# A change to a kernel

A Trainium2 kernel in raw Bass for eight cores. Each change is traced through the code before it is run; then its result is given, and at the end why.

## The inputs

From the reference program:

~~~python
kernel_name = 'mk_recurrent_d2_jaxref_r8_0ba7a1'
~~~

The reference program's inputs, by name, type and shape, before any split over the cores:

~~~text
L0_attn_x: float32 [4, 256, 512]
L0_attn_wq: float32 [512, 512]
L0_attn_wk: float32 [512, 512]
L0_attn_wv: float32 [512, 512]
L0_attn_wo: float32 [512, 512]
L0_ffn_gate_w: float32 [8, 512]
L0_ffn_gate_b: float32 [8]
L0_ffn_expert_w: float32 [8, 512, 512]
L0_ffn_expert_b: float32 [8, 512]
L1_attn_w_qkv: float32 [768, 512]
L1_attn_b_qkv: float32 [768]
L1_attn_w_dense: float32 [512, 512]
L1_attn_b_dense: float32 [512]
L1_ffn_router_w: float32 [4, 512]
L1_ffn_A: float32 [4, 16, 512]
L1_ffn_B: float32 [4, 512, 16]
~~~

## The kernel

This version passes the check below. Parts that the changes do not touch are left out, as marked.

~~~python
from collections import namedtuple
from contextlib import ExitStack
import numpy as np
import concourse.bass as bass
from concourse import mybir
from concourse.alu_op_type import AluOpType as ALU
F32 = mybir.dt.float32
F16 = mybir.dt.float16
BF16 = mybir.dt.bfloat16
U32 = mybir.dt.uint32
ACT = mybir.ActivationFunctionType
AX = mybir.AxisListType
CORES = 8
BATCH, SEQ, C = 4, 256, 512
P = 128
TILES = SEQ // P
CH = C // P
QT = (TILES, 1)
HEADS, HD = 32, 16
KV_HEADS = 8
GROUP = 4
PAIRS = GROUP // 2
GROUPS = HEADS // GROUP
BLK = 64
MAXROW = 3 * HD
FLAG = MAXROW + 2
BIG = 32768.0
VW = 2 * HD + 1
EXPERTS = 8
RANK, LORA = 16, 4
LORA_SCALE = 16.0 / RANK ** 0.5
EPS = 1e-5
NEG = -1e30
STEPS = 3 * CH
FIRST = 5
XS, WS = 16.0, 128.0
OUT = 1.0 / (XS * WS)
W_QKV0, W_QKV1 = 1536, 768
LATE = W_QKV0 // 512
ROUTER_AT = EXPERTS
A_AT = EXPERTS + LORA
W_SMALL = A_AT + LORA * RANK
SLOTS = 6
SLOT = 1024
ROPE0, COS1, SIN1, IOTA, SHUT, GATE_B, IDENT = 0, 6, 38, 70, 78, 79, 87
W_CONST = IDENT + P
B_EXP, B_O, B_Q, B_KV = 0, 32, 64, 96
Turn = namedtuple("Turn", "layer group n")
def build(nc, a):
    ctx = ExitStack()
    with ctx:
        def sb(name, shape, dt=F32):
            return ctx.enter_context(nc.sbuf_tensor(name, shape, dt))
        def ps(name, shape, dt=F32):
            return ctx.enter_context(nc.psum_tensor(name, shape, dt))
        w_qkv0 = sb("w_qkv0", [P, 2, CH, W_QKV0], F16)
# ... lines 57 to 62 left out
        bias = sb("bias", [P, 2, 512], F16)
        slots = sb("slots", [P, SLOTS, SLOT])
        const = sb("const", [P, W_CONST])
# ... lines 66 to 71 left out
        ones = sb("ones", [P, P], F16)
# ... lines 73 to 76 left out
        xn = sb("xn", [P, TILES, C])
# ... lines 78 to 81 left out
        mv = sb("mv", [P, TILES, 2])
        var_eps = sb("var_eps", [P, TILES])
        rstd = sb("rstd", [P, TILES])
        xT = sb("xT", [P, 2, CH, SEQ], F16)
# ... lines 86 to 91 left out
        kT = [sb(f"kT{i}", [P, PAIRS, 2, SEQ], F16) for i in range(2)]
        kT1 = w_exp[:, :, :, 0:512].rearrange("p a c (r n) -> p (a c) r n", r=2)
        qT1 = w_exp[:, :, :, 512:1024].rearrange("p a c (j n) -> p (a c) j n", j=PAIRS)[:, :, :, 0:P]
        qmT = sb("qmT", [P, PAIRS, SEQ], F16)
        p32 = sb("p32", [P, 4 * 512])
        rot, cosx = p32, p32[:, W_QKV1:2 * W_QKV1]
        p_hi = [sb(f"p_hi{i}", [P, 3 * 512], F16) for i in range(2)]
        p_lo = sb("p_lo", [P, 3 * 512], F16)
        recip = sb("recip", [P, TILES, GROUP])
        attn = [sb(f"attn{l}", [P, QT[l], P]) for l in range(2)]
        logits = [sb(f"logits{l}", [P, QT[l], 8]) for l in range(2)]
        top = [sb(f"top{l}", [P, QT[l], 8]) for l in range(2)]
        top_at = [sb(f"top_at{l}", [P, QT[l], 8], U32) for l in range(2)]
        top_f = [sb(f"top_f{l}", [P, QT[l], 2]) for l in range(2)]
# ... lines 106 to 117 left out
        psBW = ps("psBW", [P, 4, 512])
        psB, psW = psBW[:, 0:3, :], psBW[:, 3, :]
        psS = ps("psS", [P, 2, 512])
        psT = ps("psT", [P, 512])
        psO = ps("psO", [P, 512])
        tT = psT[:, :].bitcast(F16)
        o_ps = psO[:, 0:TILES * GROUP * (HD + 1)].rearrange("p (t h v) -> p t h v", t=TILES, h=GROUP)
        both = """x_in xn bn mv var rstd xt_ps xt_hi xt_lo proj small rope v_hi v_lo qk_hi qk_again qk_lo cleared logits top top_at top_f
            attn at_ps at_hi at_lo out th gated weighed"""
        one = """const x_out w_hi w_lo ones made masks rot cosx swap flags
            mid_raw chosen chosen_T chosenT ffn_bias ffn_in expert mixed resid
            t1 q_t k_t s_ps s_max t2 qm_t st p32 p_hi p_lo p_lo_rest pv recip
            r_bias r_exp r_first r_sel r_eg r_sum r_rec r_gate mid mid_hi mid_lo mid_ps midT delta v_ps final
            queries1 keys1 q_in k_in off_diag"""
        names = one.split() + [n + l for n in both.split() for l in "01"] + [f"staged{i}" for i in range(SLOTS)]
        s = {n: ctx.enter_context(nc.semaphore("s_" + n)) for n in names}
        block = ctx.enter_context(nc.Block())
        pieces, until = [], {}
        def expert_at(e):
            return (w_exp, 512 * e) if e < EXPERTS - LATE else (w_qkv0, 512 * (e - EXPERTS + LATE))
        def weight(name, dst, src, at, width):
            step = SLOT // width
            for c in range(0, CH, step):
                pieces.append((dst[:, :, c:c + step, at:at + width], src[:, c:c + step, :]))
            until[name] = len(pieces)
        def small_weight(name, dst, src):
            pieces.append((dst, src))
            until[name] = len(pieces)
        for part in range(3):
# ... lines 147 to 157 left out
        N = len(pieces)
        def piece(i):
            dst, src = pieces[i]
            slot = slots[:, i % SLOTS, :]
            if len(dst.shape) == 4:
                c, w = dst.shape[2:]
                return dst, slot[:, 0:c * w].rearrange("p (c w) -> p c w", c=c)
            return dst, slot[:, 0:dst.shape[2]]
        def staged(i):
            return s[f"staged{i % SLOTS}"], 16 * (i // SLOTS + 1)
        split_by = [until["exp1"] + k for k in range(2 * GROUPS + 1)]
        class Pieces:
            count = 0
            def until(self, up_to):
                lo, self.count = self.count, max(self.count, up_to)
                return range(lo, self.count)
        def heads(x, lo, hi):
            return x[:, lo:hi].rearrange("p (h d) -> p h d", d=HD)
        def stacks(l, t, part):
            if part == 1:
                return ks0[:, t] if l == 0 else ks1[:, t]
            return qs[0][:, t] if l == 0 else qs[1][:, 0, part // 2 * HEADS // 2:(part // 2 + 1) * HEADS // 2]
        def stacked(l, part, lo, hi):
            src = heads(rot, lo, hi)
            return src.unsqueeze(2).broadcast_to([P, KV_HEADS, 2, HD]) if l == 1 and part == 1 else src
        def turns(l):
            return [Turn(l, g, GROUPS * l + g) for g in range(GROUPS)]
        PROJ1 = {(1, 0): (0, 0, 256), (1, 1): (1, 512, 640), (0, 1): (2, 640, 768), (1, 2): (3, 256, 512)}
        def number0(t, part):
            return TILES * part + t
        def done(l, t):
            return t + 1 if l == 0 else TILES - t
        def maxima_before(n):
            return 3 * min(n, GROUPS) + 2 * max(n - GROUPS, 0)
        def score_banks(l):
            return 3 if l == 0 else 2
        EXPERT_ORDER = [(e, u) for e in range(6) for u in (1, 0)] + [(6, 1), (7, 1), (6, 0), (7, 0)]
        E = [("expert", *x) for x in EXPERT_ORDER]
        W = [("weights", i) for i in range(N + 1)]
        start = [("norm0", 0), ("norm0", 1), ("turn", 0, 0), ("turn", 0, 1), ("keep_warm", 6), W[2], W[5], ("flags",), ("proj", 0, 0, 0), ("small", 0), ("choose", 0), W[6],
                 ("proj", 0, 1, 0), ("stack", 0, 0, 0), W[7], ("proj", 0, 0, 1), ("stack", 0, 1, 0), W[8], ("proj", 0, 1, 1),
                 ("stack", 0, 0, 1), W[9], ("proj", 0, 0, 2), ("stack", 0, 1, 1), ("proj", 0, 1, 2)]
        lead = [("chosen",), W[10], ("bias", 0), ("bias", 1)]
        beside0 = [[[W[until["exp1"]], E[0]], [E[1], E[2]], []]] + [[[E[2 * k + 1]], [E[2 * k + 2]], []] for k in range(1, 6)] + [[[E[13]], [], []], [[E[14]], [], []]] + [
                   [[], [E[15]], [("gate", 1)]], [[], [], [W[until["q1"]], ("out0", 1)]], [[], [], [("gate", 0)]]]
        between = [("out0_rest", 1), ("out0", 0), ("out0_rest", 0), ("keep_warm", 5), ("weigh", 1), ("resid", 1), ("var", 1), ("weigh", 0), ("norm1", 1), ("resid", 0), ("var", 0),
                   ("turn", 1, 1), ("keep_warm", 6), ("norm1", 0), ("high", until["o1"]), W[until["o1"] - 1], ("proj", 1, 1, 0), ("turn", 1, 0), ("stack", 1, 1, 0), ("proj", 1, 1, 1), ("high", N),
# ... lines 205 to 209 left out
        OFF_PE = ("high", "norm0", "flags", "norm1", "weigh", "var", "gate", "gates", "add", "weights", "stack", "resid", "choose")
        def on_pe(x):
            return x[0] not in OFF_PE
        def out0_bank(t):
            return (3, 4)[t]
        def banked(jobs, order):
            out, i = [], 0
            for x in jobs:
                if x[0] in ("out0", "out0_rest"):
                    out.append((out0_bank(x[1]), *x))
                    continue
                out.append((order[i % len(order)], *x))
                i += on_pe(x)
            return out
        def placed(these, jobs):
            out = []
            for x, (first, second, third) in zip(these, jobs):
                nxt = 2 - x.group % 2 if x.layer == 0 else 1
                rest = banked(second + third, (nxt, 0))
                out.append([banked(first, (0,)), rest[:len(second)], rest[len(second):]])
            return out + [[[], banked(second, (0,)), banked(third, (1, 2))] for _, second, third in jobs[len(these):]]
        def program(job, run0, run1):
            for x in banked(start, (0, 1, 6, 2, 3, 4, 5, 6, 0, 1)):
                job(*x)
            run0(turns(0), beside0)
            for x in banked(between, (0, 5, 0, 6, 0, 1, 2, 5, 6, 0, 5)):
                job(*x)
            run1(turns(1))
            for x in end:
                job(*x)
        def in_flight(these, jobs):
            def turn(k):
                return these[k] if 0 <= k < len(these) else None
            return turn, len(these) + 3, placed(these, jobs), banked(lead, (0, 3, 4, 5))
        K_AT = PAIRS * SEQ
        def turned_queries(l):
            w = P * QT[l]
            return tT[:, 0:PAIRS * w].rearrange("p (j n) -> p j n", j=PAIRS)
        def turned_chunk(l):
            return psT[:, K_AT // 2:K_AT // 2 + P * QT[l]]
        def queries(x, pair):
            return qT[x.group % 2][:, pair, :] if x.layer == 0 else qT1[:, x.group, pair, :]
        def keys(x, pair):
            return kT[x.group % 2][:, pair, :, :] if x.layer == 0 else kT1[:, x.group, :, :]
        def scores_place(x):
            at = 0 if x.layer == 0 else 2 * (x.group % 2)
            return psBW[:, at:at + score_banks(x.layer), :]
        def exact_place(x):
            at, w = (0, 3 * 512) if x.layer == 0 else (2 * 512 * (x.group % 2), 2 * 512)
            return p32[:, at:at + w]
        def high_place(x):
            if x.layer == 1 and x.group % 3 == 2:
                return kT[1][:].rearrange("p j r n -> p (j r n)")
            return p_hi[x.group % (2, 3)[x.layer]][:, 0:512 * score_banks(x.layer)]
        def last_in_high_place(x):
            return x.n - 1 if x.layer == 0 or x.group < 2 else x.n - 2
        def low_place(x):
            if x.layer == 0 or x.group % 2 == 0:
                return p_lo[:, 0:512 * score_banks(x.layer)]
            return kT[0][:].rearrange("p j r n -> p (j r n)")
        SHARED = (GROUPS - 2, GROUPS - 1, TILES * GROUPS - 1)
        def low_share(x):
            w = 512 * score_banks(x.layer)
            return w if x.n not in SHARED else w // 2
        def last_in_place(x):
            return x.n if x.layer == 0 else max(GROUPS, x.n - 1)
        def chunked(x):
            return x is not None and x.group % 2 == 1
        @block.sync
        def _(sp):
            for t in range(TILES):
                sp.dma_start(x0[:, t, :], a["x"][:, t, :]).then_inc(s[f"x_in{t}"], 16)
            sp.dma_start(const[:], a["const"]).then_inc(s["const"], 16)
            for i in range(N):
                if i >= SLOTS:
                    sp.wait_ge(s["w_lo"], i - SLOTS + 1)
                sp.dma_start(piece(i)[1], pieces[i][1]).then_inc(staged(i)[0], 16)
            sp.wait_ge(s["final"], 1)
            sp.dma_start(a["out"], result).then_inc(s["x_out"], 16)
            sp.wait_ge(s["x_out"], 16)
        @block.gpsimd
        def _(pool):
            pool.memset(minus_half[:], -0.5).then_inc(s["masks"], 1)
            pool.memset(mask_qk[:], 0.0).then_inc(s["masks"], 1)
            pool.memset(mask_kq[:], 0.0).then_inc(s["masks"], 1)
            pool.wait_ge(s["masks"], 3)
            pool.affine_select(out=mask_qk[:], in_=mask_qk[:], compare_op=ALU.is_ge, fill=NEG, base=0,
                               pattern=[[-1, P]], channel_multiplier=1).then_inc(s["masks"], 1)
            pool.affine_select(out=mask_kq[:], in_=mask_kq[:], compare_op=ALU.is_ge, fill=NEG, base=0,
                               pattern=[[1, P]], channel_multiplier=-1).then_inc(s["masks"], 1)
            def clear(l):
                for t in range(TILES):
                    pool.memset(ks[l][:, t, :, MAXROW:FLAG], 1.0)
                    last = pool.memset(ks[l][:, t, :, FLAG + 1:BLK], 0.0)
                for t in range(QT[l]):
                    pool.memset(qs[l][:, t, :, MAXROW:FLAG], 0.0)
                    last = pool.memset(qs[l][:, t, :, FLAG + 1:BLK], 0.0)
                last.then_inc(s[f"cleared{l}"], 1)
            def clear_keys():
                pool.wait_ge(s["expert"], TILES)
                pool.memset(w_exp[:, :, :, 0:512].bitcast(F32), 0.0).then_inc(s["off_diag"], 1)
            clear(0)
            def rms(l, lo, hi, count):
                pool.wait_ge(s[f"var{l}"], count)
                pool.tensor_tensor(rstd[:, lo:hi], var_eps[:, lo:hi], minus_half[:, lo:hi], ALU.pow).then_inc(s[f"rstd{l}"], 1)
            def job(_, kind, *at):
                if kind == "var":
                    t, = at
                    rms(1, t, t + 1, done(1, t))
                elif kind == "stack":
                    l, t, part = at
                    if l == 0:
                        m = number0(t, part)
                        lo, hi = 512 * m, 512 * (m + 1)
                    else:
                        m, lo, hi = PROJ1[t, part]
                    pool.wait_ge(s[f"qk_hi{l}"], m + 1)
                    dst, src, low = stacks(l, t, part), stacked(l, part, lo, hi), (2 if part == 1 else 1) * HD
                    pool.tensor_tensor(dst[..., low:low + HD], src, dst[..., 0:HD], ALU.subtract).then_inc(s[f"qk_lo{l}"], 1)
            def low_parts(x):
                w = low_share(x)
                pool.wait_ge(s["p32"], x.n + 1)
                if x.n:
                    pool.wait_ge(s["pv"], last_in_place(x))
                pool.tensor_tensor(low_place(x)[:, 0:w], exact_place(x)[:, 0:w], high_place(x)[:, 0:w],
                                   ALU.subtract).then_inc(s["p_lo"], 1)
            def run0(these, jobs):
                turn, count, jobs, ahead = in_flight(these, jobs)
                for k in range(count):
                    if turn(k - 1) is not None:
                        low_parts(turn(k - 1))
                    for x in sum(jobs[k], []) if k < len(jobs) else []:
                        job(*x)
                    if k == 2:
                        clear_keys()
            def run1(these):
                for x in these:
                    low_parts(x)
# ... lines 348 to 352 left out
        def _(act):
            so_far = Pieces()
            def split(up_to):
                for i in so_far.until(up_to):
                    act.wait_ge(*staged(i))
                    if i == until[f"exp{EXPERTS - LATE - 1}"]:
                        act.wait_ge(s["v_ps"], TILES)
                    dst, src = piece(i)
                    act.activation(dst[:, 0], src, ACT.Copy, scale=WS).then_inc(s["w_hi"], 1)
            def job(bank, kind, *at):
                ps = bank_of[bank]
                half = ps.bitcast(F16)
                if kind in ("weights", "high"):
                    split(*at)
                elif kind == "turn":
                    l, t = at
                    act.wait_ge(s[f"xt_ps{l}"], done(l, t))
                    act.activation(xT[:, 0, :, t * P:(t + 1) * P], ps.rearrange("p (c n) -> p c n", c=CH),
                                   ACT.Copy, scale=XS).then_inc(s[f"xt_hi{l}"], 1)
                elif kind == "proj":
                    l, t, part = at
                    if l == 0 and part < 2:
                        m = number0(t, part)
                        act.wait_ge(s["proj0"], m + 1)
                        act.wait_ge(s["const"], 16)
                        src2 = ps.rearrange("p (n two) -> p n two", two=2)
                        dst2 = rot[:, 512 * m:512 * (m + 1)].rearrange("p (n two) -> p n two", two=2)
                        act.activation(dst2[:, :, 0], src2[:, :, 1], ACT.Copy, scale=rope0[:, t, 1:2])
                        act.activation(dst2[:, :, 1], src2[:, :, 0], ACT.Copy, scale=rope0[:, t, 2:3]).then_inc(s["rot"], 1)
                    elif l == 0:
                        act.wait_ge(s["v_ps"], t + 1)
                        act.activation(vs[0][:, t, :, 0:HD], heads(ps, 0, 512), ACT.Copy, scale=OUT).then_inc(s["v_hi0"], 1)
                    elif part == 1:
                        act.wait_ge(s["proj1"], PROJ1[t, part][0] + 1)
                        act.activation(vs[1][:, t, :, 0:HD], heads(ps, 128, 256), ACT.Copy, scale=OUT).then_inc(s["v_hi1"], 1)
                elif kind == "stack":
                    l, t, part = at
# ... lines 390 to 394 left out
                    dst = stacks(l, t, part)
                    act.wait_ge(s[f"rope{l}"], m + 1)
                    act.activation(dst[..., 0:HD], stacked(l, part, lo, hi), ACT.Copy).then_inc(s[f"qk_hi{l}"], 1)
                    j = 1 if part == 1 else 2
                    act.activation(dst[..., j * HD:(j + 1) * HD], stacked(l, part, lo, hi), ACT.Copy).then_inc(s[f"qk_again{l}"], 1)
                elif kind == "chosen":
                    act.wait_ge(s["chosen_T"], 1)
# ... lines 402 to 428 left out
            def turned(x):
                act.wait_ge(s["t1"], x.n + 1)
                act.activation(qT[x.group % 2][:], turned_queries(x.layer), ACT.Copy).then_inc(s["q_t"], 1)
            def with_maxima(x):
                act.wait_ge(s["t2"], x.n + 1)
                act.activation(qmT[:, :, 0:P * QT[x.layer]], turned_queries(x.layer), ACT.Copy).then_inc(s["qm_t"], 1)
# ... lines 435 to 449 left out
            def chunk_hi(x):
                l, c = x.layer, x.group // 2
                act.wait_ge(s[f"at_ps{l}"], c + 1)
                act.activation(aT[l][:, 0, c, :], turned_chunk(l), ACT.Copy, scale=XS).then_inc(s[f"at_hi{l}"], 1)
            def run0(these, jobs):
                turn, count, jobs, ahead = in_flight(these, jobs)
                turned(these[0])
                for x in ahead:
                    job(*x)
                for k in range(count):
                    mine = jobs[k] if k < len(jobs) else [[], [], []]
                    if turn(k - 1) is not None:
                        softmax(turn(k - 1), 0)
                    if turn(k) is not None and turn(k + 1) is not None:
                        turned(turn(k + 1))
                    if turn(k - 1) is not None:
                        softmax(turn(k - 1), 1)
                    for x in mine[0]:
                        job(*x)
                    if k < GROUPS:
                        split(split_by[2 * k + 1])
                    if turn(k) is not None:
                        with_maxima(turn(k))
                    if chunked(turn(k - 3)):
                        chunk_hi(turn(k - 3))
                    for x in mine[1]:
                        job(*x)
                    if k < GROUPS:
                        split(split_by[2 * k + 2])
                    for x in mine[2]:
                        job(*x)
            def run1(these):
# ... lines 482 to 494 left out
                chunk_hi(these[GROUPS - 1])
            act.wait_ge(s["masks"], 1)
            act.activation(r_bias[:], minus_half[:, 0:1], ACT.Exp)
            program(job, run0, run1)
        @block.vector
        def _(dve):
            def wait_alone(name, value):
                dve.wait_ge(s["const"], 16)
                dve.wait_ge(s[name], value)
            so_far = Pieces()
            def split(up_to):
                for i in so_far.until(up_to):
                    dst, src = piece(i)
                    dve.wait_ge(s["w_hi"], i + 1)
                    dve.scalar_tensor_tensor(out=dst[:, 1], in0=src, scalar=WS, in1=dst[:, 0],
                                             op0=ALU.mult, op1=ALU.subtract).then_inc(s["w_lo"], 1)
            def norm_stats(l, t):
                dve.bn_stats(stats[:, t, :], x0[:, t, :]).then_inc(s[f"bn{l}"], 1)
            def norm_var(l, lo, hi, count):
                dve.wait_ge(s[f"bn{l}"], count)
                for t in range(lo, hi):
                    dve.bn_aggr(mv[:, t, :], stats[:, t, :]).then_inc(s[f"mv{l}"], 1)
                dve.wait_ge(s[f"mv{l}"], count)
                dve.tensor_scalar(var_eps[:, lo:hi], mv[:, lo:hi, 1], EPS, None, ALU.add).then_inc(s[f"var{l}"], 1)
            def norm_x(l, t):
                dve.wait_ge(s[f"rstd{l}"], done(l, t))
                dve.tensor_scalar(xn[:, t, :], x0[:, t, :], mv[:, t, 0:1], rstd[:, t:t + 1],
                                  ALU.subtract, ALU.mult).then_inc(s[f"xn{l}"], 1)
            def largest(l):
                wait_alone(f"logits{l}", QT[l])
                for t in range(QT[l]):
                    dve.max(top[l][:, t, :], logits[l][:, t, :]).then_inc(s[f"top{l}"], 1)
                wait_alone(f"top{l}", QT[l])
                for t in range(QT[l]):
                    dve.max_index(top_at[l][:, t, :], top[l][:, t, :], logits[l][:, t, :]).then_inc(s[f"top_at{l}"], 1)
                dve.wait_ge(s[f"top_at{l}"], QT[l])
                dve.tensor_copy(top_f[l][:], top_at[l][:, :, 0:2]).then_inc(s[f"top_f{l}"], 1)
            def gate_logits(ps):
                dve.wait_ge(s["small0"], 1)
                for t in range(TILES):
                    dve.scalar_tensor_tensor(out=logits[0][:, t, :], in0=ps[:, EXPERTS * t:EXPERTS * (t + 1)], scalar=OUT,
                                             in1=gate_bias, op0=ALU.mult, op1=ALU.add).then_inc(s["logits0"], 1)
            def choose():
                largest(0)
                dve.wait_ge(s["top_f0"], 1)
                for t in range(TILES):
                    dve.tensor_scalar(chosen[:, t, :], iota8, top_f[0][:, t, 0:1], None, ALU.is_equal)
                    last = dve.tensor_scalar(chosen16[:, t, :], iota8, top_f[0][:, t, 0:1], None, ALU.is_equal)
                last.then_inc(s["chosen"], 1)
            def router_logits(ps):
                dve.wait_ge(s["small1"], 1)
                dve.tensor_scalar(logits[1][:, 0, 0:LORA], ps[:, 0:LORA], OUT, None, ALU.mult).then_inc(s["logits1"], 1)
                dve.tensor_copy(mid[:], ps[:, LORA:LORA + LORA * RANK]).then_inc(s["mid_raw"], 1)
            def route():
                largest(1)
                dve.tensor_scalar(r_bias[:], top[1][:, :, 0], -1.0, None, ALU.mult).then_inc(s["r_bias"], 1)
                dve.wait_ge(s["top_f1"], 1)
                dve.tensor_scalar(r_sel[:], iota8[:, 0:LORA], top_f[1][:, 0, 0:1], None, ALU.is_equal).then_inc(s["r_first"], 1)
                dve.wait_ge(s["r_first"], 1)
                dve.scalar_tensor_tensor(out=r_sel[:], in0=iota8[:, 0:LORA], scalar=top_f[1][:, 0, 1:2], in1=r_sel[:],
                                         op0=ALU.is_equal, op1=ALU.add).then_inc(s["r_sel"], 1)
            def gates():
# ... lines 557 to 573 left out
                dve.tensor_tensor(mid16[:, 1, :], mid[:], mid16[:, 0, :], ALU.subtract).then_inc(s["mid_lo"], 1)
            def flags():
                for l in range(2):
                    n_k = (HEADS, 2 * KV_HEADS)[l]
                    dve.tensor_copy(ks[l][:, 0, :, FLAG], shut.broadcast_to([P, n_k]))
                    dve.memset(ks[l][:, 1, :, FLAG], 0.0)
                    if l == 0:
                        dve.memset(qs[l][:, 0, :, FLAG], 0.0)
                    last_ = dve.memset(qs[l][:, QT[l] - 1, :, FLAG], BIG)
                last_.then_inc(s["flags"], 1)
            def job(bank, kind, *at):
                ps = bank_of[bank]
# ... lines 586 to 593 left out
                    norm_var(1, t, t + 1, done(1, t))
                elif kind == "norm1":
                    norm_x(1, *at)
                elif kind == "turn":
                    l, t = at
                    tok = slice(t * P, (t + 1) * P)
                    dve.wait_ge(s[f"xt_hi{l}"], done(l, t))
                    dve.scalar_tensor_tensor(out=xT[:, 1, :, tok], in0=ps.rearrange("p (c n) -> p c n", c=CH), scalar=XS,
                                             in1=xT[:, 0, :, tok], op0=ALU.mult, op1=ALU.subtract).then_inc(s[f"xt_lo{l}"], 1)
                elif kind == "small":
                    (gate_logits, router_logits)[at[0]](ps)
                elif kind == "choose":
                    (choose, route)[at[0]]()
                elif kind == "gates":
                    gates()
                elif kind == "proj":
                    l, t, part = at
                    if l == 0 and part < 2:
                        m = number0(t, part)
                        dst = rot[:, 512 * m:512 * (m + 1)]
                        dve.wait_ge(s["rot"], number0(t, part) + 1)
                        dve.scalar_tensor_tensor(out=dst, in0=ps, scalar=rope0[:, t, 0:1], in1=dst,
                                                 op0=ALU.mult, op1=ALU.add).then_inc(s["rope0"], 1)
                    if l == 1:
                        n_h, half = KV_HEADS if part == 1 else HEADS // 2, HD // 2
# ... lines 619 to 624 left out
                        for lo in (0, half):
                            hi = half - lo
                            last_ = dve.tensor_tensor(dst[:, :, lo:lo + half], heads(ps, 0, w)[:, :, hi:hi + half],
                                                      sin1[:, t, lo:lo + half].unsqueeze(1).broadcast_to([P, n_h, half]), ALU.mult)
                        last_.then_inc(s["swap"], 1)
                        dve.tensor_tensor(heads(cosx, at_lo, at_hi), heads(ps, 0, w),
                                          cos1[:, t, :].unsqueeze(1).broadcast_to([P, n_h, HD]), ALU.mult).then_inc(s["cosx"], 1)
# ... lines 632 to 689 left out
            def k_turned(x):
                dve.wait_ge(s["q_t"], x.n + 1)
                dst, src = kT[x.group % 2], tT[:, K_AT:K_AT + PAIRS * SEQ].rearrange("p (j n) -> p j n", j=PAIRS)
                dve.tensor_copy(dst[0:BLK, :, 0, :], src[0:BLK])
                dve.tensor_copy(dst[BLK:P, :, 1, :], src[BLK:P]).then_inc(s["k_t"], 1)
            def maxima(x):
                at, first, q = maxima_before(x.n), GROUP * x.group, qs[x.layer]
                for j in range(score_banks(x.layer)):
                    dve.wait_ge(s["s_ps"], at + j + 1)
                    if x.layer == 0 and j == 0:
                        out, src = q[:, 0, first:first + GROUP, MAXROW], psS[:, at % 2, :].rearrange("p (h k) -> p h k", h=GROUP)
                    else:
                        pair = j - (x.layer == 0)
                        out = q[:, QT[x.layer] - 1, first + PAIRS * pair:first + PAIRS * (pair + 1), MAXROW]
                        src = psS[:, (at + j) % 2, :].rearrange("p (h k) -> p h k", h=PAIRS)
                    dve.tensor_reduce(out, src, AX.X, ALU.max, negate=True).then_inc(s["s_max"], 1)
# ... lines 706 to 719 left out
            def low_rest(x):
                lo, hi = low_share(x), 512 * score_banks(x.layer)
                dve.wait_ge(s["p32"], x.n + 1)
                dve.wait_ge(s["pv"], last_in_place(x))
                dve.tensor_tensor(low_place(x)[:, lo:hi], exact_place(x)[:, lo:hi], high_place(x)[:, lo:hi],
                                  ALU.subtract).then_inc(s["p_lo_rest"], 1)
            def chunk_lo(x):
                l, c = x.layer, x.group // 2
                dve.wait_ge(s[f"at_hi{l}"], c + 1)
                dve.scalar_tensor_tensor(out=aT[l][:, 1, c, :], in0=turned_chunk(l), scalar=XS, in1=aT[l][:, 0, c, :],
                                         op0=ALU.mult, op1=ALU.subtract).then_inc(s[f"at_lo{l}"], 1)
            def run0(these, jobs):
                turn, count, jobs, ahead = in_flight(these, jobs)
                k_turned(these[0])
                for x in ahead:
                    job(*x)
                for k in range(count):
                    mine = jobs[k] if k < len(jobs) else [[], [], []]
                    if turn(k) is not None:
                        maxima(turn(k))
                        if turn(k + 1) is not None:
                            k_turned(turn(k + 1))
                    for x in mine[0]:
                        job(*x)
                    if k == GROUPS - 1:
                        low_rest(turn(k - 1))
                    if k < GROUPS:
                        split(split_by[2 * k + 1])
                    if turn(k - 2) is not None:
                        outputs(turn(k - 2))
                    if k == GROUPS:
                        low_rest(turn(k - 1))
                    if chunked(turn(k - 3)):
                        chunk_lo(turn(k - 3))
                    for x in mine[1]:
                        job(*x)
                    if k < GROUPS:
                        split(split_by[2 * k + 2])
                    for x in mine[2]:
                        job(*x)
# ... lines 760 to 783 left out
            dve.memset(logits[1][:, :, LORA:8], NEG)
            dve.memset(ones[:], XS).then_inc(s["ones"], 1)
            for t in range(TILES):
                dve.wait_ge(s[f"x_in{t}"], 16)
                norm_stats(0, t)
                norm_var(0, t, t + 1, t + 1)
            dve.wait_ge(s["const"], 16)
            dve.tensor_copy(ident16[:], ident32)
            dve.tensor_copy(identb[:], ident32).then_inc(s["made"], 1)
            program(job, run0, run1)
        @block.tensor
        def _(pe):
            def keep_warm(out, n):
                for _ in range(n):
                    pe.matmul(out, ones[:], ones[:].unsqueeze(1).broadcast_to([P, GROUP, P]), start=True, stop=True)
            pe.wait_ge(s["ones"], 1)
            keep_warm(psO[:], 12)
            pe.wait_ge(s["made"], 1)
            pe.wait_ge(s["masks"], 5)
            def product(out, lhs, t, w, lo, start=True, part=(0, STEPS)):
                at = slice(t * P, (t + 1) * P)
                steps = [(c, i, j) for c in range(CH) for i, j in ((0, 0), (0, 1), (1, 0))]
                for c, i, j in steps[slice(*part)]:
                    last_ = pe.matmul(out, lhs[:, i, c, at], w[:, j, c, lo:lo + out.shape[1]], start=start and (c, i, j) == steps[0],
                                      stop=(c, i, j) == steps[-1])
                return last_
            def add_row(out, row, at=0):
                for j in range(2):
                    pe.matmul(out, ones[row:row + 1, :], bias[row:row + 1, j, at:at + out.shape[1]], start=j == 0, stop=False)
            def turn_q(x):
                q, g, w = qs[x.layer], x.group, QT[x.layer]
                for j in range(PAIRS):
                    for t in range(w):
                        h = GROUP * g + 2 * j
                        at = (j * w + t) * P
                        last = pe.transpose(tT[:, at:at + P], q[:, t, h:h + 2, :].rearrange("p h k -> p (h k)"), ident16[:])
                return last
            def turn_qk(x):
                g, n = x.group, x.n
                if g == 0:
                    pe.wait_ge(s["qk_lo0"], 2 * TILES)
                    pe.wait_ge(s["qk_again0"], 2 * TILES)
                    pe.wait_ge(s["cleared0"], 1)
                    pe.wait_ge(s["flags"], 1)
                if n > 1:
                    pe.wait_ge(s["qm_t"], n - 1)
# ... lines 830 to 920 left out
            def turn_chunk(x):
                l, g, _ = x
                if g > 1:
                    pe.wait_ge(s[f"at_lo{l}"], g // 2)
                pe.wait_ge(s[f"attn{l}"], g + 1)
                for t in range(QT[l]):
                    last_ = pe.transpose(turned_chunk(l)[:, t * P:(t + 1) * P], attn[l][:, t, :], ident32)
                last_.then_inc(s[f"at_ps{l}"], 1)
# ... lines 929 to 946 left out
            def free(bank):
                if bank in held:
                    pe.wait_ge(*held.pop(bank))
            def job(bank, kind, *at, lo=0, hi=STEPS):
# ... lines 951 to 958 left out
                if kind == "turn":
                    l, t = at
                    pe.wait_ge(s[f"xn{l}"], done(l, t))
                    for c in range(CH):
                        last_ = pe.transpose(ps[:, c * P:(c + 1) * P], xn[:, t, c * P:(c + 1) * P], ident32)
                    last_.then_inc(s[f"xt_ps{l}"], 1)
                elif kind == "small":
                    l, = at
                    pe.wait_ge(s["w_lo"], until["small"])
                    pe.wait_ge(s[f"xt_lo{l}"], TILES)
                    for i in range(QT[l]):
                        width = EXPERTS if l == 0 else W_SMALL - ROUTER_AT
                        last_ = product(ps[:, width * i:width * (i + 1)], xT, i + TILES - QT[l], w_small, (0, ROUTER_AT)[l])
                    last_.then_inc(s[f"small{l}"], 1)
                elif kind == "proj":
                    l, t, part = at
                    if l == 0:
                        if lo == 0:
                            pe.wait_ge(s["w_lo"], until[f"qkv0_{part}"])
                        last_ = product(ps, xT, t, w_qkv0, 512 * part, part=(lo, hi))
                        if hi == STEPS:
                            last_.then_inc(s["v_ps"] if part == 2 else s["proj0"], 1)
                    else:
                        w, row, b_at, w_at = (256, B_KV, 0, 512) if part == 1 else (256, B_Q, 128 * part, 128 * part)
                        pe.wait_ge(s["w_lo"], until["kv1" if part == 1 else "q1"])
                        pe.wait_ge(s["xt_lo1"], done(1, t))
                        add_row(ps[:, 0:w], row, b_at)
                        product(ps[:, 0:w], xT, t, w_qkv1, w_at, start=False).then_inc(s["proj1"], 1)
                elif kind == "chosen":
                    pe.wait_ge(s["chosen"], 1)
                    for t in range(TILES):
                        last_ = pe.transpose(half[0:EXPERTS, t * P:(t + 1) * P], chosen16[:, t, :], ident16[:])
                    last_.then_inc(s["chosen_T"], 1)
                elif kind == "bias":
                    t, = at
                    pe.wait_ge(s["w_lo"], until["bias"])
                    pe.wait_ge(s["chosenT"], 1)
                    for j in range(2):
                        last_ = pe.matmul(ps, chosenT[:, t * P:(t + 1) * P], bias[0:EXPERTS, j, :], start=j == 0, stop=j == 1)
                    last_.then_inc(s["ffn_bias"], 1)
                elif kind == "expert":
                    e, t = at
                    if lo == 0:
                        pe.wait_ge(s["w_lo"], until[f"exp{e}"])
                    last_ = product(ps, xT, t, *expert_at(e), part=(lo, hi))
                    if hi == STEPS:
                        last_.then_inc(s["expert"], 1)
                elif kind == "out0":
                    t, = at
                    pe.wait_ge(s["w_lo"], until["o0"])
                    pe.wait_ge(s["at_lo0"], CH - 1)
                    pe.wait_ge(s["p32"], GROUPS)
                    product(ps, aT[0], t, w_o0, 0, part=(0, STEPS - 3))
                elif kind == "out0_rest":
                    t, = at
                    pe.wait_ge(s["at_lo0"], CH)
                    product(ps, aT[0], t, w_o0, 0, part=(STEPS - 3, STEPS)).then_inc(s["out0"], 1)
                elif kind == "keep_warm":
                    keep_warm(ps, *at)
                elif kind == "queries":
# ... lines 1019 to 1022 left out
                    for j in range(HEADS // 4):
                        h = HEADS // 2 * hf + 2 * j
                        last_ = pe.transpose(half[:, j * P:(j + 1) * P], qs[1][:, 0, h:h + 2, :].rearrange("p h k -> p (h k)"), ident16[:])
                    last_.then_inc(s["queries1"], 1)
                elif kind == "keys":
                    hf, = at
                    pe.wait_ge(s["qk_lo1"], PROJ1[0, 1][0] + 1)
                    pe.wait_ge(s["qk_again1"], PROJ1[0, 1][0] + 1)
                    for h in range(KV_HEADS // 2):
                        for t in range(TILES):
                            last_ = pe.transpose(half[:, h * SEQ + t * P:h * SEQ + (t + 1) * P],
                                                 ks1[:, t, KV_HEADS // 2 * hf + h].rearrange("p r k -> p (r k)"), ident16[:])
                    last_.then_inc(s["keys1"], 1)
                elif kind == "mid":
                    pe.wait_ge(s["mid_lo"], 1)
                    pe.wait_ge(s["p32"], TILES * GROUPS - 1)
                    pe.transpose(half[:, 0:P], mid16[:].rearrange("p a n -> p (a n)"), ident16[:]).then_inc(s["mid_ps"], 1)
                elif kind == "delta":
                    pe.wait_ge(s["w_lo"], N)
                    pe.wait_ge(s["s_max"], maxima_before(TILES * GROUPS))
                    pe.wait_ge(s["midT"], 1)
                    for j in range(2):
                        last_ = pe.matmul(ps, midT[0:(P, P // 2)[j], :], w_b[0:(P, P // 2)[j], j, :], start=j == 0, stop=j == 1)
                    last_.then_inc(s["delta"], 1)
                elif kind == "out1":
                    pe.wait_ge(s["at_lo1"], hi // 3)
                    last_ = product(ps, aT[1], 0, w_o1, 0, start=False, part=(lo, hi))
                    if hi == STEPS:
                        last_.then_inc(s["out1"], 1)
            def large(x):
                return x[0] == "expert"
            def run0(these, jobs):
                turn, count, jobs, ahead = in_flight(these, jobs)
                turn_qk(these[0])
                for x in ahead:
                    job(*x)
                for k in range(count):
                    mine = jobs[k] if k < len(jobs) else [[], [], []]
                    mine = [[x for x in y if on_pe(x[1:])] for y in mine]
                    cut = [x for x in mine[0][:1] if large(x[1:])] if turn(k) is not None else []
                    busy = bool(mine[1])
                    def between():
                        if turn(k + 1) is not None:
                            x = turn(k - 4)
                            if chunked(x):
                                pe.wait_ge(s[f"at_lo{x.layer}"], x.group // 2 + 1)
                            turn_qk(turn(k + 1))
                        for x in cut:
                            job(*x, hi=FIRST)
                    if turn(k) is not None:
                        scores(turn(k), between)
                        for x in cut:
                            job(*x, lo=FIRST)
                        for x in mine[0][len(cut):]:
                            job(*x)
                    drain = mine[1] if turn(k) is None else []
                    for x in drain:
                        job(*x, hi=FIRST)
                    if turn(k - 2) is not None and (busy or turn(k) is None):
                        values(turn(k - 2))
                    if turn(k) is not None:
                        pe.wait_ge(s["s_max"], maxima_before(turn(k).n + 1))
                        if turn(k + 1) is not None:
                            pe.wait_ge(s["k_t"], turn(k).n + 2)
                    if chunked(turn(k - 3)):
                        turn_chunk(turn(k - 3))
                    for x in drain:
                        job(*x, lo=FIRST)
                    if turn(k) is not None:
                        turn_q(turn(k)).then_inc(s["t2"], 1)
                        for x in mine[1]:
                            job(*x)
                        if not busy and turn(k - 2) is not None:
                            values(turn(k - 2))
                        scores_t(turn(k))
                    for x in mine[2]:
                        job(*x)
# ... lines 1100 to 1134 left out
            def out1_bias(bank, _):
                pe.wait_ge(s["s_max"], maxima_before(TILES * GROUPS))
                add_row(bank_of[bank], B_O)
            def job_or_rest(bank, kind, *at):
                job(bank, kind, *at, lo=STEPS - 3 if kind == "out1" else 0)
            program(job_or_rest, run0, run1)
def kernel(**inputs):
# ... lines 1142 to 1146 left out
    def chunks(w):
        return w.T.reshape(CH, P, -1).transpose(1, 0, 2)
    bias = np.zeros((P, 512), np.float32)
    bias[B_EXP:B_EXP + EXPERTS] = v["L0_ffn_expert_b"]
    bias[B_O] = v["L1_attn_b_dense"]
    bias[B_Q] = v["L1_attn_b_qkv"][order][:512]
# ... lines 1153 to 1168 left out
    for core in range(CORES):
# ... lines 1170 to 1177 left out
        tables += [np.tile(np.arange(8), (P, 1)), np.full((P, 1), 0.0 if half else -BIG), np.tile(v["L0_ffn_gate_b"], (P, 1)), np.eye(P)]
# ... lines 1179 to 1182 left out
    aps = {name[3:]: nc.dram_tensor(name, x.shape, mybir.dt.from_np(x.dtype), kind="ExternalInput").ap() for name, x in in_maps[0].items()}
    aps["out"] = nc.dram_tensor("out", (P, C), F32, kind="ExternalOutput").ap()
# ... lines 1185 to 1188 left out
~~~

## The check

Each version is built for the chip and then run in the instruction-level simulator with its race detector on. The run must end, and the outputs must be finite and agree with the reference within bounds. A version can fail by a data race, a semaphore race, a deadlock, NaN or inf, wrong values, a read of memory that it has not written, or a refusal by the build. The simulator fills memory that was never written with NaN and refuses most reads of bytes that still belong to an earlier tile.

## Change 1, to the kernel above

~~~diff
--- before.py
+++ after.py
@@ -33,6 +33,7 @@
 NEG = -1e30
 STEPS = 3 * CH
 FIRST = 5
+WHOLE = 2
 XS, WS = 16.0, 128.0
 OUT = 1.0 / (XS * WS)
 W_QKV0, W_QKV1 = 1536, 768
@@ -95,7 +96,9 @@
         qmT = sb("qmT", [P, PAIRS, SEQ], F16)
         p32 = sb("p32", [P, 4 * 512])
         rot, cosx = p32, p32[:, W_QKV1:2 * W_QKV1]
-        p_hi = [sb(f"p_hi{i}", [P, 3 * 512], F16) for i in range(2)]
+        p_his = sb("p_his", [P, 2, 3 * 512], F16)
+        p_hi = [p_his[:, i, :] for i in range(2)]
+        x32T = p_his[:].rearrange("p i n -> p (i n)").bitcast(F32)[:, 0:CH * SEQ].rearrange("p (c n) -> p c n", c=CH)
         p_lo = sb("p_lo", [P, 3 * 512], F16)
         recip = sb("recip", [P, TILES, GROUP])
         attn = [sb(f"attn{l}", [P, QT[l], P]) for l in range(2)]
@@ -124,7 +127,7 @@
         o_ps = psO[:, 0:TILES * GROUP * (HD + 1)].rearrange("p (t h v) -> p t h v", t=TILES, h=GROUP)
         both = """x_in xn bn mv var rstd xt_ps xt_hi xt_lo proj small rope v_hi v_lo qk_hi qk_again qk_lo cleared logits top top_at top_f
             attn at_ps at_hi at_lo out th gated weighed"""
-        one = """const x_out w_hi w_lo ones made masks rot cosx swap flags
+        one = """const x_32 x_out w_hi w_lo ones made masks rot cosx swap flags
             mid_raw chosen chosen_T chosenT ffn_bias ffn_in expert mixed resid
             t1 q_t k_t s_ps s_max t2 qm_t st p32 p_hi p_lo p_lo_rest pv recip
             r_bias r_exp r_first r_sel r_eg r_sum r_rec r_gate mid mid_hi mid_lo mid_ps midT delta v_ps final
@@ -163,11 +166,13 @@
                 c, w = dst.shape[2:]
                 return dst, slot[:, 0:c * w].rearrange("p (c w) -> p c w", c=c)
             return dst, slot[:, 0:dst.shape[2]]
+        def halves(n):
+            return n - WHOLE
         def staged(i):
             return s[f"staged{i % SLOTS}"], 16 * (i // SLOTS + 1)
         split_by = [until["exp1"] + k for k in range(2 * GROUPS + 1)]
         class Pieces:
-            count = 0
+            count = WHOLE
             def until(self, up_to):
                 lo, self.count = self.count, max(self.count, up_to)
                 return range(lo, self.count)
@@ -194,8 +199,8 @@
         EXPERT_ORDER = [(e, u) for e in range(6) for u in (1, 0)] + [(6, 1), (7, 1), (6, 0), (7, 0)]
         E = [("expert", *x) for x in EXPERT_ORDER]
         W = [("weights", i) for i in range(N + 1)]
-        start = [("norm0", 0), ("norm0", 1), ("turn", 0, 0), ("turn", 0, 1), ("keep_warm", 6), W[2], W[5], ("flags",), ("proj", 0, 0, 0), ("small", 0), ("choose", 0), W[6],
-                 ("proj", 0, 1, 0), ("stack", 0, 0, 0), W[7], ("proj", 0, 0, 1), ("stack", 0, 1, 0), W[8], ("proj", 0, 1, 1),
+        start = [("norm0", 0), ("norm0", 1), ("turn", 0, 0), ("turn", 0, 1), ("keep_warm", 3), ("flags",), W[4], ("proj", 0, 0, 0), W[5], ("proj", 0, 1, 0),
+                 ("stack", 0, 0, 0), W[6], ("small", 0), ("choose", 0), ("stack", 0, 1, 0), W[7], ("proj", 0, 0, 1), W[8], ("proj", 0, 1, 1),
                  ("stack", 0, 0, 1), W[9], ("proj", 0, 0, 2), ("stack", 0, 1, 1), ("proj", 0, 1, 2)]
         lead = [("chosen",), W[10], ("bias", 0), ("bias", 1)]
         beside0 = [[[W[until["exp1"]], E[0]], [E[1], E[2]], []]] + [[[E[2 * k + 1]], [E[2 * k + 2]], []] for k in range(1, 6)] + [[[E[13]], [], []], [[E[14]], [], []]] + [
@@ -229,7 +234,7 @@
                 out.append([banked(first, (0,)), rest[:len(second)], rest[len(second):]])
             return out + [[[], banked(second, (0,)), banked(third, (1, 2))] for _, second, third in jobs[len(these):]]
         def program(job, run0, run1):
-            for x in banked(start, (0, 1, 6, 2, 3, 4, 5, 6, 0, 1)):
+            for x in banked(start, (0, 1, 6, 2, 4, 3, 5, 6, 0, 1)):
                 job(*x)
             run0(turns(0), beside0)
             for x in banked(between, (0, 5, 0, 6, 0, 1, 2, 5, 6, 0, 5)):
@@ -281,8 +286,10 @@
                 sp.dma_start(x0[:, t, :], a["x"][:, t, :]).then_inc(s[f"x_in{t}"], 16)
             sp.dma_start(const[:], a["const"]).then_inc(s["const"], 16)
             for i in range(N):
-                if i >= SLOTS:
-                    sp.wait_ge(s["w_lo"], i - SLOTS + 1)
+                if SLOTS <= i < SLOTS + WHOLE:
+                    sp.wait_ge(s["proj0"], TILES)
+                elif i >= SLOTS:
+                    sp.wait_ge(s["w_lo"], halves(i - SLOTS + 1))
                 sp.dma_start(piece(i)[1], pieces[i][1]).then_inc(staged(i)[0], 16)
             sp.wait_ge(s["final"], 1)
             sp.dma_start(a["out"], result).then_inc(s["x_out"], 16)
@@ -367,6 +374,9 @@
                 elif kind == "turn":
                     l, t = at
                     act.wait_ge(s[f"xt_ps{l}"], done(l, t))
+                    if l == 0:
+                        act.activation(x32T[:, :, t * P:(t + 1) * P], ps.rearrange("p (c n) -> p c n", c=CH),
+                                       ACT.Copy, scale=XS * WS).then_inc(s["x_32"], 1)
                     act.activation(xT[:, 0, :, t * P:(t + 1) * P], ps.rearrange("p (c n) -> p c n", c=CH),
                                    ACT.Copy, scale=XS).then_inc(s[f"xt_hi{l}"], 1)
                 elif kind == "proj":
@@ -505,7 +515,7 @@
             def split(up_to):
                 for i in so_far.until(up_to):
                     dst, src = piece(i)
-                    dve.wait_ge(s["w_hi"], i + 1)
+                    dve.wait_ge(s["w_hi"], halves(i + 1))
                     dve.scalar_tensor_tensor(out=dst[:, 1], in0=src, scalar=WS, in1=dst[:, 0],
                                              op0=ALU.mult, op1=ALU.subtract).then_inc(s["w_lo"], 1)
             def norm_stats(l, t):
@@ -807,6 +817,14 @@
                     last_ = pe.matmul(out, lhs[:, i, c, at], w[:, j, c, lo:lo + out.shape[1]], start=start and (c, i, j) == steps[0],
                                       stop=(c, i, j) == steps[-1])
                 return last_
+            def whole_product(out, t):
+                pe.wait_ge(s["x_32"], t + 1)
+                at = slice(t * P, (t + 1) * P)
+                for c in range(CH):
+                    if c % 2 == 0:
+                        pe.wait_ge(*staged(c // 2))
+                    last_ = pe.matmul(out, x32T[:, c, at], piece(c // 2)[1][:, c % 2, :], start=c == 0, stop=c == CH - 1)
+                return last_
             def add_row(out, row, at=0):
                 for j in range(2):
                     pe.matmul(out, ones[row:row + 1, :], bias[row:row + 1, j, at:at + out.shape[1]], start=j == 0, stop=False)
@@ -964,7 +982,7 @@
                     last_.then_inc(s[f"xt_ps{l}"], 1)
                 elif kind == "small":
                     l, = at
-                    pe.wait_ge(s["w_lo"], until["small"])
+                    pe.wait_ge(s["w_lo"], halves(until["small"]))
                     pe.wait_ge(s[f"xt_lo{l}"], TILES)
                     for i in range(QT[l]):
                         width = EXPERTS if l == 0 else W_SMALL - ROUTER_AT
@@ -973,14 +991,16 @@
                 elif kind == "proj":
                     l, t, part = at
                     if l == 0:
-                        if lo == 0:
-                            pe.wait_ge(s["w_lo"], until[f"qkv0_{part}"])
-                        last_ = product(ps, xT, t, w_qkv0, 512 * part, part=(lo, hi))
+                        if part:
+                            pe.wait_ge(s["w_lo"], halves(until[f"qkv0_{part}"]))
+                            last_ = product(ps, xT, t, w_qkv0, 512 * part, part=(lo, hi))
+                        else:
+                            last_ = whole_product(ps, t)
                         if hi == STEPS:
                             last_.then_inc(s["v_ps"] if part == 2 else s["proj0"], 1)
                     else:
                         w, row, b_at, w_at = (256, B_KV, 0, 512) if part == 1 else (256, B_Q, 128 * part, 128 * part)
-                        pe.wait_ge(s["w_lo"], until["kv1" if part == 1 else "q1"])
+                        pe.wait_ge(s["w_lo"], halves(until["kv1" if part == 1 else "q1"]))
                         pe.wait_ge(s["xt_lo1"], done(1, t))
                         add_row(ps[:, 0:w], row, b_at)
                         product(ps[:, 0:w], xT, t, w_qkv1, w_at, start=False).then_inc(s["proj1"], 1)
@@ -991,7 +1011,7 @@
                     last_.then_inc(s["chosen_T"], 1)
                 elif kind == "bias":
                     t, = at
-                    pe.wait_ge(s["w_lo"], until["bias"])
+                    pe.wait_ge(s["w_lo"], halves(until["bias"]))
                     pe.wait_ge(s["chosenT"], 1)
                     for j in range(2):
                         last_ = pe.matmul(ps, chosenT[:, t * P:(t + 1) * P], bias[0:EXPERTS, j, :], start=j == 0, stop=j == 1)
@@ -999,13 +1019,13 @@
                 elif kind == "expert":
                     e, t = at
                     if lo == 0:
-                        pe.wait_ge(s["w_lo"], until[f"exp{e}"])
+                        pe.wait_ge(s["w_lo"], halves(until[f"exp{e}"]))
                     last_ = product(ps, xT, t, *expert_at(e), part=(lo, hi))
                     if hi == STEPS:
                         last_.then_inc(s["expert"], 1)
                 elif kind == "out0":
                     t, = at
-                    pe.wait_ge(s["w_lo"], until["o0"])
+                    pe.wait_ge(s["w_lo"], halves(until["o0"]))
                     pe.wait_ge(s["at_lo0"], CH - 1)
                     pe.wait_ge(s["p32"], GROUPS)
                     product(ps, aT[0], t, w_o0, 0, part=(0, STEPS - 3))
@@ -1038,7 +1058,7 @@
                     pe.wait_ge(s["p32"], TILES * GROUPS - 1)
                     pe.transpose(half[:, 0:P], mid16[:].rearrange("p a n -> p (a n)"), ident16[:]).then_inc(s["mid_ps"], 1)
                 elif kind == "delta":
-                    pe.wait_ge(s["w_lo"], N)
+                    pe.wait_ge(s["w_lo"], halves(N))
                     pe.wait_ge(s["s_max"], maxima_before(TILES * GROUPS))
                     pe.wait_ge(s["midT"], 1)
                     for j in range(2):
~~~

### Trace

1. The hunks in order.
- Constant `WHOLE = 2`.
- `p_hi0`/`p_hi1` become views of one tensor `p_his` [P, 2, 1536] F16. `x32T` is an F32 view of the same bytes.
- Semaphore `x_32` is added.
- `halves(n) = n - WHOLE`, and `Pieces.count` starts at 2.
- `start` is reordered: `W[2]` goes, `W[4]` comes, `small`/`choose` follow `proj(0,1,0)`, and keep_warm goes 6 to 3. Its bank order swaps 3 and 4.
- The SP piece loop waits `proj0` for i = 6, 7 and `halves(...)` on `w_lo` later.
- ACT `turn` for l = 0 gets a second activation, into `x32T`.
- DVE `split` waits `halves(i + 1)` on `w_hi`.
- PE gets `whole_product`, used for part 0 of layer 0.
- The `w_lo` waits for small, qkv0, kv1/q1, bias, exp, o0 and delta are lowered by 2.

2. Views. `p_his` holds 2*1536*2 = 6144 bytes per partition, as the two old tensors did together, so SBUF does not grow. The F32 view has 1536 elements and `[:, 0:CH * SEQ]` takes 1024 of them, reshaped to [P, 4, 256]. `p_hi[i]` is now an AP, and its printed use `p_hi[...][:, 0:512 * score_banks(...)]` slices an AP. In bounds.

3. Which pieces are 0 and 1? `weight` with width 512 has step 1024/512 = 2, so a 4-chunk matrix gives two pieces of shape [P, 2, 2, 512]. The loop `for part in range(3)` is first, its body is left out. The old order put `W[2]` ahead of the first projection, which fits `until["qkv0_0"] == 2`. `piece(0)[1]` is [P, 2, 512] over slot 0 and `piece(1)[1]` is the same over slot 1. In `whole_product`, c = 0, 1 read slot 0 and c = 2, 3 read slot 1, each [P, 512]. Chunk c of `x32T` meets chunk c of the weights.

4. Operand legality. The stationary operand is F32 [128, 128], the moving operand F32 [128, 512], and the output one 2 KiB bank. The Trainium skill's TensorE page gives a moving maximum of 128x512 for all dtypes and fp32 accumulation into PSUM. Both operands are in SBUF and of one dtype. `start=c == 0` and `stop=c == 3` bracket four matmuls. Legal.

5. Scale. Formerly the product was (16x)(128w). Now `scale=XS * WS` gives 2048x times raw w, the same factor, so the rope constants still fit. Nothing is rounded to F16, so accuracy does not fall.

6. Who writes `x32T` first? ACT `turn` (0,0) writes columns 0:128 and increments `x_32` to 1, and `turn` (0,1) writes 128:256 for 2. PE waits `t + 1` and reads exactly those columns. The slot reads wait `staged(0)` = (`staged0`, 16) and `staged(1)` = (`staged1`, 16). Closed.

7. Is there a PSUM conflict from the second ACT read? Both activations read banks 0 and 1 after `xt_ps0`. DVE reads after `xt_hi0`, carried by the later of the two. The PSUM page calls ScalarE's queue strict FIFO, and `x_32` precedes `xt_hi`, so ACT is out of the bank when DVE enters. No collision.

8. Can ACT overwrite `x32T` through `p_hi` before PE has read it? `softmax` is left out in part, but ACT runs it inside `run0`, after `start`. There, `proj` (0,1,0) on ACT does `act.wait_ge(s["proj0"], m + 1)` with m = 1. `proj0` = 2 comes from the last matmul of the second `whole_product`, and matmuls complete in program order. Every `x32T` read therefore precedes that wait and every later `p_hi` write. Closed by that wait.

9. Slot reuse. Piece 6 goes to slot 0 and piece 7 to slot 1; SP waits `proj0 >= 2`. PE order is t = 0 part 0 (1), then t = 1 part 0 (2), so both slots are read out. For i = 8, `halves(3)` = 1: the first `w_lo` increment is piece 2, the occupant of slot 2. For i = 20, `halves(15)` = 13, which is pieces 2 to 14, and slot 20 % 6 = 2 held piece 14. For i = N-1, `halves(N - 6)` = N-8 covers pieces up to N-7. Correct.
   `staged0` rises from 16 to 32 only with piece 6, issued after PE's waits for 16 have passed. ACT's first wait there is 32, for piece 6. No two increments compete.

10. Split counts. `so_far` starts at 2 on ACT and on DVE, so ACT's first `w_hi` is piece 2 and DVE at i = 2 waits `halves(3)` = 1. At i = N-1 it waits N-2, which equals the total. The delta wait `halves(N)` = N-2 is reachable. `split_by` and the arguments of `weights` remain piece indices, which `until(up_to)` still takes as such.
    A left-out line that waits on `w_lo` with an old count would differ, but every printed wait is shifted. `run1` is partly left out, and no conclusion rests on it.

11. Does the new start order deadlock?
- PE: two turns, keep_warm, proj m0, proj m1, small, proj m2, m3, then part 2.
- DVE: flags, W[4], rope m0, W[5], rope m1, W[6], small, choose, W[7], rope m2, W[8], rope m3, W[9].
- ACT: W[4], rot m0, W[5], rot m1, stack 000, W[6], stack 010, W[7], and on.

The m0 and m1 projections need no split. `small` needs its pieces within W[6]; the old order had it after W[5], so it fits. PE m2 needs qkv0_1, and DVE reaches W[7] before rope m2, as in the old order. Piece 6, needed by W[7], waits only on `proj0` = 2, reached without it. ACT's stack 000 needs `rope0 >= 1`, and DVE gets there after W[4], which needs ACT only up to W[4]. Stack 010 needs `rope0 >= 2`, reached by DVE after W[5] and ACT's rot m1. No cycle. Pool's stacks keep their order.

12. Banks. The PE jobs take 0, 1, 6, then proj m0 in 2, proj m1 in 4, small in 3, then 5, 6, 0, 1. Before, small had 3 and proj m1 had 4, so the swap keeps each job's bank. `taken` is partly left out, but the job-to-bank pairs are unchanged.

13. Does anyone still read the unwritten half weights `w_qkv0[..., 0:512]`? Expert 5 reads these columns, but after its own pieces, through `halves(until["exp5"])`. ACT gates that write with `v_ps >= TILES`. No printed reader comes earlier.

14. Semaphores: 60 from `both`, 56 from `one`, 6 staged, so 122, below the 256 on the core, of which some are reserved.

15. Weighing. No fault was found. The riskiest new access is `x32T` sharing bytes with `p_hi`, closed by ACT's `proj0` wait for m = 1. The slot reads by PE are closed by `sp.wait_ge(s["proj0"], TILES)`. What is left is a possible unshifted wait in unseen lines. The forecast is a pass.

Verdict before the run: it passes the check (chance of passing: 87 in 100).

### Result

The version passed the check. It also gave the right result on a Trainium2 chip.

## Why change 1 passed

A near version failed with a data race:

~~~text
PsumBankConflict: PSUM bank conflict (core 0): Activation READ(psBW) and the earlier DVE READ(psBW) both use PSUM bank 3, partitions 0-31, and nothing orders them: the earlier instruction is DVE instruction #19 and engine Activation is only synchronized with DVE instructions through #17.
[cut]
~~~

From that version to this one:

~~~diff
--- before.py
+++ after.py
@@ -126,7 +126,7 @@
         tT = psT[:, :].bitcast(F16)
         o_ps = psO[:, 0:TILES * GROUP * (HD + 1)].rearrange("p (t h v) -> p t h v", t=TILES, h=GROUP)
-        both = """x_in x_32 xn bn mv var rstd xt_ps xt_hi xt_lo proj small rope v_hi v_lo qk_hi qk_again qk_lo cleared logits top top_at top_f
+        both = """x_in xn bn mv var rstd xt_ps xt_hi xt_lo proj small rope v_hi v_lo qk_hi qk_again qk_lo cleared logits top top_at top_f
             attn at_ps at_hi at_lo out th gated weighed"""
-        one = """const x_out w_hi w_lo ones made masks rot cosx swap flags
+        one = """const x_32 x_out w_hi w_lo ones made masks rot cosx swap flags
             mid_raw chosen chosen_T chosenT ffn_bias ffn_in expert mixed resid
             t1 q_t k_t s_ps s_max t2 qm_t st p32 p_hi p_lo p_lo_rest pv recip
@@ -375,4 +375,7 @@
                     l, t = at
                     act.wait_ge(s[f"xt_ps{l}"], done(l, t))
+                    if l == 0:
+                        act.activation(x32T[:, :, t * P:(t + 1) * P], ps.rearrange("p (c n) -> p c n", c=CH),
+                                       ACT.Copy, scale=XS * WS).then_inc(s["x_32"], 1)
                     act.activation(xT[:, 0, :, t * P:(t + 1) * P], ps.rearrange("p (c n) -> p c n", c=CH),
                                    ACT.Copy, scale=XS).then_inc(s[f"xt_hi{l}"], 1)
@@ -605,8 +608,4 @@
                     l, t = at
                     tok = slice(t * P, (t + 1) * P)
-                    if l == 0:
-                        dve.wait_ge(s["xt_ps0"], t + 1)
-                        dve.tensor_scalar(x32T[:, :, tok], ps.rearrange("p (c n) -> p c n", c=CH), XS * WS, None,
-                                          ALU.mult).then_inc(s["x_320"], 1)
                     dve.wait_ge(s[f"xt_hi{l}"], done(l, t))
                     dve.scalar_tensor_tensor(out=xT[:, 1, :, tok], in0=ps.rearrange("p (c n) -> p c n", c=CH), scalar=XS,
@@ -820,5 +819,5 @@
                 return last_
             def whole_product(out, t):
-                pe.wait_ge(s[f"x_320"], t + 1)
+                pe.wait_ge(s["x_32"], t + 1)
                 at = slice(t * P, (t + 1) * P)
                 for c in range(CH):
~~~

The place most easily broken is the extra PSUM read that fills `x32T`. PE fills a bank with the transposes and increments `xt_ps0`, after which the bank must be read for `x32T`, for the high part and for the low part. In this version ACT makes the first two reads one after the other. DVE enters only after `dve.wait_ge(s[f"xt_hi{l}"], done(l, t))`, whose count the second activation gives, so the two engines never hold the bank together.

The near version had DVE make the copy after `dve.wait_ge(s["xt_ps0"], t + 1)`. ACT's read of the same bank waited for the same PE count, so nothing ordered the two. The message reports this as "Activation READ(psBW) and the earlier DVE READ(psBW)" in PSUM bank 3. DVE instruction #19 is likely that `tensor_scalar`; the message does not print its source line. The rule is on the PSUM page: two engines in one bank and quadrant collide, reads against reads included.

The other risks close too. `proj0` at 2 precedes ACT's later `p_hi` writes and SP's refill of slots 0 and 1, and PE waits for `x_32` and for both slots.

The trace in hindsight. The forecast was right. Step 7 decided it, by `xt_hi0` being carried by the second activation; the near version's message confirms that this was the real risk. One phrase there is loose: "Both activations read banks 0 and 1". Those are indices into `bank_of`, whose definition is not printed; the message names PSUM bank 3 of `psBW` for the likely pair. The ordering argument does not depend on the number. Step 12 names `taken`, which stands nowhere in the printed code; the printed bookkeeping of banks is `held`, and the job-to-bank pairs it lists are right. The other counts hold on recount: 6144 bytes, 122 semaphores, N-8 at the last refill. Steps 3, 8, 10 and 11 rested partly on left-out lines (piece order, `softmax`, unseen `w_lo` waits, `until["small"]`); the pass settles those doubts for the simulator, and the chip run gave the right result.

To carry over. When a change adds another read of a PSUM bank that two engines already read in turn, check that the new read stands before the increment that hands the bank over, or after the second engine's wait for it. A wait on the producer's count alone lets both readers in at once.
